# Expert-loop software pipeline of the FFN deepened by one step across the Scalar, Vector and Tensor engines

A Trainium2 kernel in raw Bass, reviewed for correctness before it was run.

## The reference

~~~python
import numpy as np
import jax
import jax.numpy as jnp
def _softmax(x, axis=-1):
    return jax.nn.softmax(x, axis=axis)
def _gelu(x):
    return jax.nn.gelu(x, approximate=True)
def _silu(x):
    return jax.nn.silu(x)
def _sigmoid(x):
    return jax.nn.sigmoid(x)
def _layernorm(x, axis=-1, eps=1e-05):
    m = jnp.mean(x, axis=axis, keepdims=True)
    v = jnp.var(x, axis=axis, keepdims=True)
    return (x - m) / jnp.sqrt(v + eps)
def _scatter_add(tgt, idx, src, axis=0):
    return tgt.at[idx].add(src)
def _segment_sum(src, seg, n):
    return jax.ops.segment_sum(src, seg, n)
kernel_name = 'mk_xattn_ffn_d1_seqx_r8_073fe8'
def setup_inputs(seed: int=0):
    np.random.seed(seed)
    _w = jnp.asarray
    def _rec_inputs():
        import jax
        import jax.numpy as jnp
        _rk = jax.random.key(seed)
        x = 7.22e-05 + 1 * jax.random.normal(jax.random.fold_in(_rk, 1), (8, 128, 256), jnp.float32)
        _lenS = 128 - jax.random.randint(jax.random.fold_in(_rk, 7), (8,), 0, max(1, 128 // 4) + 1, jnp.int32)
        _lenS2 = 128 - jax.random.randint(jax.random.fold_in(_rk, 8), (8,), 0, max(1, 128 // 4) + 1, jnp.int32)
        _ctx_512P = jax.random.normal(jax.random.fold_in(_rk, 11), (8, 16, 64), jnp.float32)
        _ctx_512c = jax.random.dirichlet(jax.random.fold_in(_rk, 511), 0.3 * jnp.ones((16,), jnp.float32), (8, 128))
        _ctx_512t = jnp.einsum('bsk,bkd->bsd', _ctx_512c, _ctx_512P)
        _ctx_512t = _ctx_512t * jax.lax.rsqrt(jnp.mean(jnp.square(_ctx_512t)) + 1e-12) * 0.953939
        ctx_512 = -0.000514642 + 1.00011 * (_ctx_512t + 0.3 * jax.random.normal(jax.random.fold_in(_rk, 611), (8, 128, 64), jnp.float32))
        return (x, ctx_512)
    x, ctx_512 = _rec_inputs()
    def _L0_xattn_setup():
        import jax, jax.numpy as jnp
        import numpy as np
        B, S, H, NH, L = (2, 256, 256, 16, 64)
        HD = H // NH
        key = jax.random.key(seed)
        k1, k2, k3, k4, k5 = jax.random.split(key, 5)
        scale = 0.02
        return {'q': jax.random.normal(k1, (B, S, H), dtype=jnp.float32), 'latent_kv': jax.random.normal(k2, (B, S, L), dtype=jnp.float32), 'Wq': jax.random.normal(k3, (H, H), dtype=jnp.float32) * scale, 'Wkv_expand': jax.random.normal(k4, (2 * H, L), dtype=jnp.float32) * scale, 'Wout': jax.random.normal(k5, (H, H), dtype=jnp.float32) * scale}
    _L0_xattn_all = _L0_xattn_setup()
    _L0_xattn_in = {k: v for k, v in _L0_xattn_all.items() if k in ('Wq', 'Wkv_expand', 'Wout')}
    del _L0_xattn_all
    def _L0_ffn_setup():
        import jax, jax.numpy as jnp
        import numpy as np
        TOP_K = 2
        SCALING = 2.0
        key = jax.random.key(seed)
        ks = jax.random.split(key, 10)
        B, S, H, I, E, R = (1, 64, 256, 128, 8, 16)
        w = 1.0 / np.sqrt(H)
        inp = {'x': jax.random.normal(ks[0], (B, S, H), jnp.float32), 'gate_weight': jax.random.normal(ks[1], (E, H), jnp.float32) * w, 'gate_lora_A': jax.random.normal(ks[2], (R, H), jnp.float32) * 0.02, 'gate_lora_B': jax.random.normal(ks[3], (E, R), jnp.float32) * 0.02, 'gate_up_proj': jax.random.normal(ks[4], (E, H, 2 * I), jnp.float32) * w, 'down_proj': jax.random.normal(ks[5], (E, I, H), jnp.float32) * (1.0 / np.sqrt(I)), 'gup_lora_A': jax.random.normal(ks[6], (E, R, H), jnp.float32) * 0.02, 'gup_lora_B': jax.random.normal(ks[7], (E, 2 * I, R), jnp.float32) * 0.02, 'down_lora_A': jax.random.normal(ks[8], (E, R, I), jnp.float32) * 0.02, 'down_lora_B': jax.random.normal(ks[9], (E, H, R), jnp.float32) * 0.02}
        return inp
    _L0_ffn_all = _L0_ffn_setup()
    _L0_ffn_in = {k: v for k, v in _L0_ffn_all.items() if k in ('gate_weight', 'gate_lora_A', 'gate_lora_B', 'gate_up_proj', 'down_proj', 'gup_lora_A', 'gup_lora_B', 'down_lora_A', 'down_lora_B')}
    del _L0_ffn_all
    return {'x': x, 'ctx_512': ctx_512, 'L0_xattn_Wq': _L0_xattn_in['Wq'], 'L0_xattn_Wkv_expand': _L0_xattn_in['Wkv_expand'], 'L0_xattn_Wout': _L0_xattn_in['Wout'], 'L0_ffn_gate_weight': _L0_ffn_in['gate_weight'], 'L0_ffn_gate_lora_A': _L0_ffn_in['gate_lora_A'], 'L0_ffn_gate_lora_B': _L0_ffn_in['gate_lora_B'], 'L0_ffn_gate_up_proj': _L0_ffn_in['gate_up_proj'], 'L0_ffn_down_proj': _L0_ffn_in['down_proj'], 'L0_ffn_gup_lora_A': _L0_ffn_in['gup_lora_A'], 'L0_ffn_gup_lora_B': _L0_ffn_in['gup_lora_B'], 'L0_ffn_down_lora_A': _L0_ffn_in['down_lora_A'], 'L0_ffn_down_lora_B': _L0_ffn_in['down_lora_B']}
def reference(x, ctx_512, L0_xattn_Wq, L0_xattn_Wkv_expand, L0_xattn_Wout, L0_ffn_gate_weight, L0_ffn_gate_lora_A, L0_ffn_gate_lora_B, L0_ffn_gate_up_proj, L0_ffn_down_proj, L0_ffn_gup_lora_A, L0_ffn_gup_lora_B, L0_ffn_down_lora_A, L0_ffn_down_lora_B):
    import jax
    import jax.numpy as jnp
    def _L0_xattn_ref(q, latent_kv, Wq, Wkv_expand, Wout):
        import jax, jax.numpy as jnp
        import numpy as np
        B, S, H, NH, L = (2, 256, 256, 16, 64)
        HD = H // NH
        b, sq, _ = q.shape
        sk = latent_kv.shape[1]
        qp = q @ Wq.T
        kv = latent_kv @ Wkv_expand.T
        k, v = jnp.split(kv, 2, axis=-1)
        qh = qp.reshape(b, sq, NH, HD).transpose(0, 2, 1, 3)
        kh = k.reshape(b, sk, NH, HD).transpose(0, 2, 1, 3)
        vh = v.reshape(b, sk, NH, HD).transpose(0, 2, 1, 3)
        inv_sqrt_d = 1.0 / jnp.sqrt(jnp.float32(HD))
        scores = jnp.einsum('bhqd,bhkd->bhqk', qh, kh) * inv_sqrt_d
        causal = jnp.tril(jnp.ones((sq, sk), dtype=bool))
        scores = jnp.where(causal, scores, jnp.finfo(scores.dtype).min)
        attn = jax.nn.softmax(scores, axis=-1)
        out = jnp.einsum('bhqk,bhkd->bhqd', attn, vh)
        out = out.transpose(0, 2, 1, 3).reshape(b, sq, H)
        return out @ Wout.T
    def _L0_ffn_ref(x, gate_weight, gate_lora_A, gate_lora_B, gate_up_proj, down_proj, gup_lora_A, gup_lora_B, down_lora_A, down_lora_B):
        import jax, jax.numpy as jnp
        import numpy as np
        TOP_K = 2
        SCALING = 2.0
        B, S, H = x.shape
        xf = x.reshape(-1, H)
        gate_delta = SCALING * (gate_lora_B @ gate_lora_A)
        router_logits = xf @ gate_weight.T + xf @ gate_delta.T
        probs = jax.nn.softmax(router_logits.astype(jnp.float32), axis=-1)
        routing_weights, selected = jax.lax.top_k(probs, TOP_K)
        routing_weights = routing_weights / routing_weights.sum(-1, keepdims=True)
        routing_weights = routing_weights.astype(xf.dtype)
        gup = jnp.einsum('th,eho->teo', xf, gate_up_proj)
        gup = gup + SCALING * jnp.einsum('ter,eor->teo', jnp.einsum('th,erh->ter', xf, gup_lora_A), gup_lora_B)
        gates, h = jnp.split(gup, 2, axis=-1)
        h = jax.nn.silu(gates) * h
        out = jnp.einsum('tei,eih->teh', h, down_proj)
        out = out + SCALING * jnp.einsum('ter,ehr->teh', jnp.einsum('tei,eri->ter', h, down_lora_A), down_lora_B)
        out_sel = jnp.take_along_axis(out, selected[:, :, None], axis=1)
        y = jnp.einsum('tkh,tk->th', out_sel, routing_weights)
        return y.reshape(B, S, H)
    x = x + _L0_xattn_ref(_layernorm(x, axis=-1), ctx_512, L0_xattn_Wq, L0_xattn_Wkv_expand, L0_xattn_Wout)
    x = x + _L0_ffn_ref(_layernorm(x, axis=-1), L0_ffn_gate_weight, L0_ffn_gate_lora_A, L0_ffn_gate_lora_B, L0_ffn_gate_up_proj, L0_ffn_down_proj, L0_ffn_gup_lora_A, L0_ffn_gup_lora_B, L0_ffn_down_lora_A, L0_ffn_down_lora_B)
    return x
_drawn_inputs = setup_inputs
def setup_inputs(seed=0):
    import zlib
    import numpy as np
    out = dict(_drawn_inputs(seed))
    spreads = {}
    factors = {'L0_xattn_Wq': 24.096, 'L0_ffn_down_lora_A': 3.872, 'L0_ffn_down_lora_B': 3.886}
    for name, (base, spread) in spreads.items():
        noise = np.random.default_rng([zlib.crc32(name.encode()), seed]).standard_normal(out[name].shape)
        drawn = base * np.exp(spread * noise) if base else spread * noise
        out[name] = jnp.asarray(drawn.astype(out[name].dtype))
    for name, factor in factors.items():
        out[name] = (out[name] * factor).astype(out[name].dtype)
    return out
~~~

## The kernel before

This version passed the check below.

Parts that the change does not touch are left out, as marked.

~~~python
import concourse.bass as bass
from concourse import mybir
from contextlib import ExitStack
F32 = mybir.dt.float32
F32R = mybir.dt.float32r
BF16 = mybir.dt.bfloat16
ALU = mybir.AluOpType
ACT = mybir.ActivationFunctionType
AX = mybir.AxisListType
def cross_attention_moe_kernel(nc, x, ctx_kv, Wq, Wkv, Wout, gate_w, gate_A, gate_B,
                               gate_up, down, gup_A, gup_B, down_A, down_B, out):
    P = 128
    B, S, H = x.shape
    L = ctx_kv.shape[2]
    HD = 16
    NH = H // HD
    E = gate_w.shape[0]
    R = gate_A.shape[0]
    I = down.shape[1]
    HC = H // P
    NT = B
    GT = 4
    NG = NT // GT
    GN = GT * P
    NC = NH // 4
    VW = HD + 1
    SLOTS_Q = (0, 0, 0, 1, 1, 2)
    SLOTS_K = (0, 1, 2, 0, 1, 0)
    NS = len(SLOTS_Q)
    KS = NS * HD
    KM = KS + 3
    SCALE = 0.25
    LORA = 2.0
    EPS = 1e-5
    MASKED = -2.0 ** 127
    ONE_ONE = 1.00193786621093750
    ORDER = (2, 3, 0, 1)
    ROUTER_AT = GT + 1
    HEAD_AT = lambda i: i % HC * (NH // HC) + i // HC
    NM = (HC + 1) * E // 2
    EARLY = 6
    MERGE_BANK = lambda n: (3, 3, 4, 3, 4, 5)[n] if n < EARLY else (4, 6)[n % 2]
    MERGE_STEPS = (NM - EARLY) // 2
    ctx = ExitStack()
    with ctx:
        def sb(name, shape, dt=F32):
            return ctx.enter_context(nc.sbuf_tensor(name, shape, dt))
        def sem(name):
            return ctx.enter_context(nc.semaphore(name))
# ... lines 50 to 120 left out
        w_parts = sb("w_parts", [P, GT, 3, E], BF16)
        wT = sb("wT", [3 * E, NG, GN], BF16)
        pick = sb("pick", [3 * E, E, P], BF16)
        dnA_bd = raw[:, :].rearrange("p (e n) -> p e n", e=E)
        with nc.sbuf_tensor("upA_bd", [P, E, H], F32) as upA_bd:
# ... lines 126 to 128 left out
        with ExitStack() as early:
            def sbe(name, shape, dt=F32):
                return early.enter_context(nc.sbuf_tensor(name, shape, dt))
# ... lines 132 to 137 left out
        qk_dram = nc.dram_tensor("qk_parts", (2, NT, 3, HD, NH // HC, HC, P), BF16, kind="Internal").ap()
        bank = [ctx.enter_context(nc.psum_tensor(f"bank{i}", [P, 512], F32)) for i in range(8)]
        X2_BANK = lambda t: (bank[7][:, HC * P:2 * HC * P] if t < NT - 1 else bank[5][:, 0:HC * P])\
            .rearrange("p (a n) -> p a n", a=HC)
        QK_BANK = lambda j: bank[(5, 6, 7, 2)[j]]
        QK_PART = lambda j, t: parts[:, j // HC, t, :, j % HC, :]
        def merge_slice(w_up, w_dn, n):
            if n < HC * E // 2:
                c, e0 = divmod(2 * n, E)
                return w_up[:, c, e0:e0 + 2, :]
            e0 = 2 * n - HC * E
            return w_dn[:, e0:e0 + 2, :]
        ld = {n: sem("ld_" + n) for n in ("x0", "x1", "ctx", "wq", "wkv", "wo", "gate", "upA", "upB",
                                          "dnA", "dnB", "up", "dn")}
        stack_loaded = [sem(f"stack_loaded{i}") for i in range(3)]
# ... lines 153 to 166 left out
        def _(sp):
            for g in range(NG):
                if g == 0:
                    sp.dma_start(x_sb[:, 0:GT, :], x_v[:, 0:GT, :]).then_inc(ld["x0"], 16)
# ... lines 171 to 181 left out
            sp.dma_start(wo_raw[:, :, :], Wout.rearrange("(c p) h -> p c h", p=P)).then_inc(ld["wo"], 16)
            sp.dma_start(gw_raw[:, :], gate_w).then_inc(ld["gate"], 16)
            sp.dma_start(ga_raw[:, :], gate_A).then_inc(ld["gate"], 16)
            sp.dma_start(gb_raw[:, :], gate_B).then_inc(ld["gate"], 16)
            for c in range(HC):
                sp.dma_start(up_w[:, c, :, :], gate_up.rearrange("e (c p) o -> c p e o", p=P)[c]).then_inc(ld["up"], 16)
# ... lines 188 to 216 left out
            for b in range(NT):
# ... lines 218 to 221 left out
                if b + 3 < NT:
                    load_stack(b + 3)
            for g in range(NG):
                for k in range(2):
                    sp.wait_ge(S_("out_ready"), 2 * g + k + 1)
                    t0 = g * GT + 2 * k
                    sp.dma_start(out_v[:, t0:t0 + 2, :], x_sb[:, t0:t0 + 2, :]).then_inc(S_("stored"), 16)
            sp.wait_ge(S_("stored"), 16 * 2 * NG)
        @block.gpsimd
        def _(pool):
# ... lines 232 to 283 left out
            def merge_low(n):
                if n == 0:
                    pool.wait_ge(S_("k_written"), 16 * 3 * NG)
                    pool.wait_ge(S_("q_written"), 16 * 3 * NG)
                    pool.wait_ge(S_("k_part3"), 2 * NG)
                    pool.wait_ge(S_("q_part3"), 2 * NG)
                    pool.wait_ge(S_("v_proj"), 2 * NG)
                    pool.wait_ge(S_("q_proj"), 2 * NG)
                pool.wait_ge(S_("highs_ready"), n + 1)
                pool.tensor_tensor(merge_slice(up_lo, dn_lo, n), merge_slice(up_w, dn_w, n),
# ... lines 294 to 314 left out
        def _(act):
# ... lines 316 to 331 left out
            for ic in range(HC):
                high(wqT_hi[:, ic, :].rearrange("p (a d h) -> p a h d", a=HC, d=HD),
                     bank[2][:, ic * H:(ic + 1) * H].rearrange("p (a h d) -> p a h d", a=HC, d=HD), "wq_hi_ready", SCALE)
            for g in range(NG):
                act.wait_ge(S_("c_T"), g + 1)
                if g:
# ... lines 338 to 366 left out
                act.wait_ge(S_("merged"), n + 1)
                high(merge_slice(up_hi, dn_hi, n), merge_slice(up_w, dn_w, n), "highs_ready")
            def copy_logits(g, bk):
                act.wait_ge(S_("lgT_ready"), g + 1)
                high(lgT[:, :], bk[0:E, :], "lgT_copied")
            def exp_logits(g):
                act.wait_ge(S_("lsub_ready"), g + 1)
                act.activation(lexp[:, :, :], lsub[:, :, :], ACT.Exp).then_inc(S_("lexp_ready"), 1)
            def copy_weights(g, bk):
                act.wait_ge(S_("wT_ready"), g + 1)
                act.activation(wT[:, g, :], bk[0:3 * E, 0:GN // 2].bitcast(BF16), ACT.Copy).then_inc(S_("wT_copied"), 1)
            def mT_copy(b):
                act.wait_ge(S_("mT_ready"), b + 1)
                if b:
                    act.wait_ge(m_loaded[(b - 1) % 2], 16 * ((b - 1) // 2 + 1))
                act.activation(mT[:, :], bank[6][0:3 * NH, HC * P:HC * P + P // 2].bitcast(BF16), ACT.Copy).then_inc(S_("mT_copied"), 1)
            def exp_chunk(b, c):
                act.wait_ge(S_("sT_ready"), NC * b + c + 1)
                if b >= 2 and c == 0:
                    act.wait_ge(S_("pv_done"), b - 1)
                act.activation(probsT[:, b % 2, 4 * c:4 * c + 4, :].rearrange("p h n -> p (h n)"),
                               bank[2 + c % 2][:, :], ACT.Exp).then_inc(S_("exp_done"), 1)
            def silu_step(n):
                act.wait_ge(S_("gate_ready"), n + 1)
                if n >= 2:
                    act.wait_ge(S_("gated_ready"), n - 1)
                act.activation(silu[:, n % 2, :], bank[n % 2][:, :], ACT.Silu).then_inc(S_("silu_ready"), 1)
            def x2T_high(t):
                act.wait_ge(S_("x2_T"), t + 1)
                high(xT_hi[:, :, t * P:(t + 1) * P], X2_BANK(t), "x2T_hi")
            for n in range(EARLY // 2):
                merge_high(n)
            mT_copy(0)
            exp_chunk(0, 0)
            exp_chunk(0, 1)
            merge_high(EARLY - 3)
            merge_high(EARLY - 2)
            for b in range(NT + 1):
                if b >= 1:
                    act.wait_ge(S_("pv_done"), b)
                    if b >= 2:
                        act.wait_ge(S_("on_ready"), b - 1)
                    high(oT_sb[:, :, :].rearrange("p a n -> p (a n)"), bank[4][:, :], "oT_copied")
                if b == ROUTER_AT + 3:
                    copy_weights(0, bank[4])
                if b < NT:
                    exp_chunk(b, 2)
                if b + 1 < NT:
                    mT_copy(b + 1)
                if b < NT:
                    exp_chunk(b, 3)
                if b >= 2:
                    x2T_high(b - 2)
                if b == ROUTER_AT + 1:
                    exp_logits(0)
                if b >= 1:
                    act.wait_ge(S_("o_T"), b)
                    if b >= 2:
                        act.wait_ge(S_("o_out"), b - 1)
                    high(oT_hi[:, :, :].rearrange("p a n -> p (a n)"), bank[6][:, 0:HC * P], "oT_hi_ready")
                if b == 0:
                    merge_high(EARLY - 1)
                if b < MERGE_STEPS:
                    merge_high(EARLY + 2 * b)
                if b + 1 < NT:
                    exp_chunk(b + 1, 0)
                    exp_chunk(b + 1, 1)
                if 1 <= b <= MERGE_STEPS:
                    merge_high(EARLY + 2 * b - 1)
                if b == ROUTER_AT:
                    copy_logits(0, bank[6])
                if b == NT - 1:
                    act.wait_ge(S_("lows_ready"), NM)
                    silu_step(0)
            silu_step(1)
            for n in range(NG * E):
                k = n % 2
                act.wait_ge(S_("h_ready"), n + 1)
                if n >= 2:
                    act.wait_ge(S_("down_done"), n - 1)
                high(h_hi[:, k, :], h_f[:, k, :], "h_hi_ready")
                if n + 2 < NG * E:
                    silu_step(n + 2)
                if n == 0:
                    x2T_high(NT - 1)
                if n == 2:
                    copy_logits(1, bank[5])
                if n == 3:
                    exp_logits(1)
                if n == 5:
                    copy_weights(1, bank[5])
        @block.vector
        def _(dve):
            step = [0]
            def link(ins):
                step[0] += 1
                ins.then_inc(S_("dve_chain"), 1)
                dve.wait_ge(S_("dve_chain"), step[0])
            def low(out_, in_, hi, done, scale=1.0):
                dve.scalar_tensor_tensor(out=out_, in0=in_, scalar=scale, in1=hi.bitcast(F32), op0=ALU.mult,
                                         op1=ALU.subtract).then_inc(S_(done), 1)
            def norm_stats(which, t, done, src=None):
                link(dve.bn_stats(stats[:, which, t, :], x_sb[:, t, :]))
                dve.bn_aggr(mv[:, which, t, :], stats[:, which, t, :]).then_inc(S_(done), 1)
            def normalise(which, t, out_, done):
                dve.tensor_scalar(out_, x_sb[:, t, :], mv[:, which, t, 0:1], rstd[:, which, t:t + 1],
                                  ALU.subtract, ALU.mult).then_inc(S_(done), 1)
            def normalise_group(g):
                dve.wait_ge(S_("rstd1_ready"), g + 1)
                if g:
                    dve.wait_ge(S_("x_T"), HC * g)
                for t in range(GT):
                    normalise(0, g * GT + t, xhat[:, t, :], "xhat_ready")
            dve.memset(wkv_lo[L:P, :].bitcast(F32), 0.0).then_inc(S_("wkv_zero"), 1)
            dve.memset(wr_hi[:, :, :].bitcast(F32), 0.0).then_inc(S_("wr_zero"), 1)
            dve.memset(wr_lo[:, :, :].bitcast(F32), 0.0).then_inc(S_("wr_zero"), 1)
            def group_stats(g):
                dve.wait_ge(ld[f"x{g}"], 16)
                for t in range(g * GT, (g + 1) * GT):
                    norm_stats(0, t, "mv1_ready")
            def input_lows(g):
                dve.wait_ge(S_("cT_hi"), g + 1)
                low(cT[L:P, :], bank[4][L:P, :], cT[L:P, :], "cT_lo")
                for ic in range(HC):
                    dve.wait_ge(S_("xT_hi_ready"), HC * g + ic + 1)
                    low(xT_lo[:, ic, xT_src(g)], bank[ic][:, :], xT_hi[:, ic, xT_src(g)], "xT_lo_ready")
            def remainder(g, i):
                j = ORDER[i]
                dve.wait_ge(S_("part1"), 4 * g + i + 1)
                if g:
                    if i < HC:
                        dve.wait_ge(S_("k_part3"), HC * (g - 1) + i + 1)
                    else:
                        dve.wait_ge(S_("q_part3"), HC * (g - 1) + i - HC + 1)
                dve.tensor_tensor(rest[:, i, :].rearrange("p (t n) -> p t n", t=GT),
                                  QK_BANK(j)[:, :].rearrange("p (t n) -> p t n", t=GT), QK_PART(j, 0), ALU.subtract)\
                    .then_inc(S_("rest_ready"), 1)
            def q_third_part(g, i):
                dve.wait_ge(S_("part2"), 4 * g + i + 1)
                dve.tensor_tensor(QK_PART(ORDER[i], 2), rest[:, i, :].rearrange("p (t n) -> p t n", t=GT),
                                  QK_PART(ORDER[i], 1), ALU.subtract).then_inc(S_("q_part3"), 1)
            def merge(n):
                if n == 0:
                    dve.wait_ge(ld["up"], 32)
                if n == HC * E // 2:
                    dve.wait_ge(ld["dn"], 16)
                dve.wait_ge(S_("lora_product"), n + 1)
                w = merge_slice(up_w, dn_w, n)
                dve.tensor_tensor(w, bank[MERGE_BANK(n)][:, :].rearrange("p (e n) -> p e n", e=2), w, ALU.add)\
                    .then_inc(S_("merged"), 1)
            group_stats(0)
            dve.wait_ge(S_("wkv_hi_ready"), 2)
            for a in range(HC):
                cols = slice(a * P, (a + 1) * P)
                low(wkv_lo[0:L, cols].rearrange("p (d h) -> p h d", d=HD),
                    bank[3][0:L, cols].rearrange("p (h d) -> p h d", d=HD),
                    wkv_hi[0:L, cols].rearrange("p (d h) -> p h d", d=HD), "wkv_lo_ready")
# ... lines 524 to 557 left out
            def max_chunk(b, c):
                dve.wait_ge(S_("s_ready"), NC * b + c + 1)
                dve.reduce_max(m_sb[:, b % 2, 4 * c:4 * c + 4], bank[c % 2][:, :].rearrange("p (h n) -> p h n", h=4), AX.X)\
                    .then_inc(S_("max_done"), 1)
            def h_low(n):
                k = n % 2
                dve.wait_ge(S_("h_hi_ready"), n + 1)
# ... lines 565 to 604 left out
            def add_residual(g):
                dve.wait_ge(S_("down_done"), (g + 1) * E)
                for k in range(2):
                    t0 = g * GT + 2 * k
                    dve.tensor_tensor(x_sb[:, t0:t0 + 2, :], bank[6 + k][:, :].rearrange("p (t n) -> p t n", t=2),
                                      x_sb[:, t0:t0 + 2, :], ALU.add).then_inc(S_("out_ready"), 1)
            def gate(n):
                k = n % 2
                if n == 0:
# ... lines 614 to 616 left out
                dve.tensor_tensor(gated[:, k, :], bank[2 + k][:, :], silu[:, k, :], ALU.mult).then_inc(S_("gated_ready"), 1)
            def weigh(n):
                k = n % 2
                dve.wait_ge(S_("gated_ready"), n + 1)
                dve.wait_ge(S_("weight_ready"), n + 1)
                dve.tensor_tensor(h_f[:, k, :], bank[4][:, :], gated[:, k, :], ALU.mult).then_inc(S_("h_ready"), 1)
            for c in range(NC):
                max_chunk(0, c)
            max_parts(0)
            merge(EARLY - 3)
            max_chunk(1, 0)
            max_chunk(1, 1)
            max_chunk(1, 2)
            max_chunk(1, 3)
            merge(EARLY - 2)
            dve.wait_ge(S_("router_consts"), 1)
            def x2_normalise(t):
                dve.wait_ge(S_("rstd2_ready"), t + 1)
                if t:
                    dve.wait_ge(S_("x2_T"), t)
                normalise(1, t, x2hat[:, :], "x2hat_ready")
            def x2T_low(t):
                dve.wait_ge(S_("x2T_hi"), t + 1)
                low(xT_lo[:, :, t * P:(t + 1) * P], X2_BANK(t), xT_hi[:, :, t * P:(t + 1) * P], "x2T_lo")
            on = bank[5][:, :].rearrange("p (h w) -> p h w", h=NH)
            def softmax_denominators(b):
                dve.wait_ge(S_("on_ready"), b + 1)
                dve.reciprocal(r_den[:, :], on[:, :, HD]).then_inc(S_("r_den_ready"), 1)
            def softmax_divide(b):
                dve.wait_ge(S_("r_den_ready"), b + 1)
                dve.tensor_tensor(o_nat[:, :, :], on[:, :, 0:HD], r_den[:, :, None].to_broadcast([P, NH, HD]), ALU.mult)\
                    .then_inc(S_("o_nat_ready"), 1)
            for b in range(NT + 1):
                if b + 1 < NT:
                    max_parts(b + 1)
                if b == 0:
                    q_third_part(1, 2)
                    q_third_part(1, 3)
                    merge(EARLY - 1)
                if b >= 2:
                    x2_normalise(b - 2)
                if b >= 1:
                    softmax_denominators(b - 1)
                    softmax_divide(b - 1)
                if b == NT:
                    gate(0)
                if b == ROUTER_AT + 1:
                    route_logits(0, bank[1])
                if b < MERGE_STEPS:
                    merge(EARLY + 2 * b)
                if b >= 2:
                    x2T_low(b - 2)
                if b + 2 < NT:
                    max_chunk(b + 2, 0)
                if 1 <= b <= NT:
                    dve.wait_ge(S_("oT_hi_ready"), b)
                    low(oT_lo[:, :, :].rearrange("p a n -> p (a n)"), bank[6][:, 0:HC * P],
                        oT_hi[:, :, :].rearrange("p a n -> p (a n)"), "oT_lo_ready")
                if b + 2 < NT:
                    max_chunk(b + 2, 1)
                    max_chunk(b + 2, 2)
                if 1 <= b <= NT:
                    t = b - 1
                    if b == ROUTER_AT + 1:
                        route_choose(0)
                    if b == ROUTER_AT + 2:
                        route_weights(0)
                    if b == NT:
                        weigh(0)
                    dve.wait_ge(S_("o_out"), b)
                    dve.tensor_tensor(x_sb[:, t, :], bank[7][:, 0:H], x_sb[:, t, :], ALU.add).then_inc(S_("x1_ready"), 1)
                    if b == NT:
                        h_low(0)
                    dve.wait_ge(S_("x1_ready"), b)
                    norm_stats(1, t, "mv2_ready")
                if b < MERGE_STEPS:
                    merge(EARLY + 2 * b + 1)
                if b + 2 < NT:
                    max_chunk(b + 2, 3)
            for n in range(NG * E):
                g, e = divmod(n, E)
                k = n % 2
                if n:
                    weigh(n)
                if n + 1 < NG * E:
                    gate(n + 1)
                if n == 1:
                    x2T_low(NT - 1)
                if n == E:
                    add_residual(0)
                if n:
                    h_low(n)
                if n == 0:
                    x2_normalise(NT - 1)
                if n == 3:
                    route_logits(1, bank[5])
                    route_choose(1)
                if n == 4:
                    route_weights(1)
            add_residual(1)
        @block.tensor
        def _(pe):
            def products(out_, pairs, done=None, start=True, stop=True, **kw):
                for i, (a, m) in enumerate(pairs):
                    last = pe.matmul(out_, a, m, start=start and i == 0, stop=stop and i == len(pairs) - 1, **kw)
                if done:
                    last.then_inc(S_(done), 1)
            def transpose_twice(out_, in_):
                pe.transpose(out_[0:L, :], in_, ident[:, :])
                return pe.matmul(out_[L:P, :], in_, ident[:, :], start=True, stop=True)
            pe.wait_ge(S_("ident_made"), 1)
            pe.wait_ge(ld["wkv"], 16)
            for oc in range(2 * HC):
                last = transpose_twice(bank[3][:, oc * P:(oc + 1) * P], wkv_raw[:, oc, :])
            last.then_inc(S_("wkv_T"), 1)
            def context_T(g):
                if g == 0:
                    pe.wait_ge(ld["ctx"], 16)
                else:
                    pe.wait_ge(S_("v_ready"), 2 * g)
                for t in range(GT):
                    last = transpose_twice(bank[4][:, t * P:(t + 1) * P], ctx_sb[:, g * GT + t, :])
                last.then_inc(S_("c_T"), 1)
            def x_T(g):
                pe.wait_ge(S_("xhat_ready"), GT * (g + 1))
                if g:
                    pe.wait_ge(S_("xT_lo_ready"), HC * g)
                for ic in range(HC):
                    for t in range(GT):
                        last = pe.transpose(bank[ic][:, t * P:(t + 1) * P], xhat[:, t, ic * P:(ic + 1) * P], ident[:, :])
                    last.then_inc(S_("x_T"), 1)
            def kv_proj(g):
                pe.wait_ge(S_("wkv_lo_ready"), HC + 1)
                pe.wait_ge(S_("wkv_zero"), 1)
                pe.wait_ge(S_("wkv_hi_ready"), 2)
                pe.wait_ge(S_("wq_lo_ready"), HC * HC)
                pe.wait_ge(S_("cT_lo"), g + 1)
                if g:
                    pe.wait_ge(S_("rest_ready"), 4 * g)
                    pe.wait_ge(S_("v_ready"), 2 * g)
                for oc in range(HC):
                    cols = slice(oc * P, (oc + 1) * P)
                    products(QK_BANK(HC + oc)[:, :], [(wkv_hi[:, cols], cT[:, :]), (wkv_lo[:, cols], cT[:, :])], "k_proj")
                if g:
                    pe.wait_ge(S_("merged"), 1)
                for k in range(2):
                    for t in range(2):
                        tok = slice((2 * k + t) * P, (2 * k + t + 1) * P)
                        products(bank[3 + k][:, t * H:(t + 1) * H],
                                 [(cT[:, tok], wkv_hi[:, H:2 * H]), (cT[:, tok], wkv_lo[:, H:2 * H])],
                                 "v_proj" if t else None)
            def q_proj(g):
                pe.wait_ge(S_("xT_lo_ready"), HC * (g + 1))
                for oc in range(HC):
                    cols = slice(oc * P, (oc + 1) * P)
                    products(QK_BANK(oc)[:, :],
                             [(w[:, ic, cols], xt[:, ic, xT_src(g)]) for ic in range(HC)
                              for w, xt in ((wqT_hi, xT_hi), (wqT_hi, xT_lo), (wqT_lo, xT_hi))], "q_proj")
            pe.wait_ge(ld["wq"], 16)
            for ic in range(HC):
                for oc in range(HC):
                    last = pe.transpose(bank[2][:, ic * H + oc * P:ic * H + (oc + 1) * P],
                                        wq_raw[:, oc, ic * P:(ic + 1) * P], ident[:, :])
            last.then_inc(S_("wq_T"), 1)
            context_T(0)
            x_T(0)
            kv_proj(0)
            q_proj(0)
            x_T(1)
            context_T(1)
            pe.wait_ge(ld["gate"], 48)
            pe.wait_ge(S_("v_ready"), 2)
            pe.transpose(bank[3][0:R, 0:E], gb_raw[:, :], ident[0:E, 0:E]).then_inc(S_("gb_T"), 1)
# ... lines 790 to 797 left out
            def lora_product(n):
# ... lines 799 to 801 left out
                if n == 1:
                    pe.wait_ge(S_("v_ready"), 2 * NG)
                if n in (3, 4, 6):
                    pe.wait_ge(S_("merged"), {3: 2, 4: 3, 6: 5}[n])
                if n == 5:
                    pe.wait_ge(S_("rest_ready"), 4 * NG)
                if n == 7:
                    pe.wait_ge(S_("mT_copied"), 2)
                if n == HC * E // 2:
                    pe.wait_ge(S_("dnA_spread"), 1)
                for k in range(2):
                    out_ = bank[MERGE_BANK(n)][:, k * H:(k + 1) * H]
                    if n < HC * E // 2:
                        c, e0 = divmod(2 * n, E)
                        pair = (upA_bd[:, e0 + k, c * P:(c + 1) * P], loraBT[:, 0, :])
                    else:
# ... lines 818 to 821 left out
            pe.wait_ge(ld["wo"], 16)
            pe.wait_ge(S_("xT_lo_ready"), HC * NG)
            for ic in range(HC):
                for oc in range(HC):
# ... lines 826 to 835 left out
            def s_chunk(b, c):
                n = NC * b + c
                if c == 0:
                    pe.wait_ge(stack_loaded[b % 3], 16 * 6 * (b // 3 + 1))
                if b == 0 and c == 0:
                    pe.wait_ge(S_("wo_lo_ready"), 1)
                    pe.wait_ge(S_("wr_lo_ready"), 1)
# ... lines 843 to 864 left out
            def max_T(b):
                if b == 0:
                    pe.wait_ge(S_("rest_ready"), 4 * NG)
                if b > 2:
                    pe.wait_ge(S_("oT_lo_ready"), b - 2)
# ... lines 870 to 891 left out
            def gate_up_half(n, half, done):
                g, e = divmod(n, E)
                cols = slice(half * I, (half + 1) * I)
                products(bank[2 * half + n % 2][:, :],
                         [(w[:, ic, e, cols], xt[:, ic, xT_src(g)]) for ic in range(HC)
                          for w, xt in ((up_hi, xT_hi), (up_hi, xT_lo), (up_lo, xT_hi))], done)
            def gate_step(n):
                if n >= 2:
                    pe.wait_ge(S_("silu_ready"), n - 1)
                gate_up_half(n, 0, "gate_ready")
            def up_step(n):
                if n >= 2:
                    pe.wait_ge(S_("gated_ready"), n - 1)
                gate_up_half(n, 1, "up_ready")
            def weight_step(n):
                g, e = divmod(n, E)
                if e == 0:
                    pe.wait_ge(S_("wT_copied"), g + 1)
# ... lines 910 to 912 left out
            def down_step(n):
                g, e = divmod(n, E)
                k = n % 2
                pe.wait_ge(S_("h_lo_ready"), n + 1)
                if n == 0:
                    pe.wait_ge(S_("x1_ready"), NT)
                    pe.wait_ge(S_("x2T_lo"), NT - 1)
                if e == 0 and g:
                    pe.wait_ge(S_("out_ready"), 2 * g)
                for t in range(GT):
                    tok = slice(t * P, (t + 1) * P)
                    for i, (a, w) in enumerate(((h_hi, dn_hi), (h_hi, dn_lo), (h_lo, dn_hi))):
                        last = pe.matmul(bank[6 + t // 2][:, (t % 2) * H:(t % 2 + 1) * H], a[:, k, tok], w[:, e, :],
                                         start=e == 0 and t % 2 == 0 and i == 0, stop=e == E - 1 and i == 2,
                                         skip_group_check=True)
                last.then_inc(S_("down_done"), 1)
# ... lines 929 to 948 left out
            for b in range(NT + 1):
                if b == NT:
                    up_step(1)
                if b < NT:
                    sT_chunk(b, 2)
                    sT_chunk(b, 3)
                if b == NT - 1:
                    pe.wait_ge(S_("lows_ready"), NM)
                    pe.wait_ge(S_("lsub_ready"), 1)
                    gate_step(1)
                if b + 1 < NT:
                    max_T(b + 1)
                if 1 <= b <= NT:
                    pe.wait_ge(S_("oT_copied"), b)
                    if b == 1:
                        pe.wait_ge(S_("merged"), EARLY)
                    for c in range(4):
                        last = pe.transpose(bank[5][:, c * P:(c + 1) * P], oT_sb[:, c, :], ident[:, :])
                    last.then_inc(S_("on_ready"), 1)
                if b < MERGE_STEPS:
                    lora_product(EARLY + 2 * b)
                if b >= 2:
                    x2_T(b - 2)
                if b == ROUTER_AT + 1:
                    pe.wait_ge(S_("max_done"), NC * NT)
                    lg_T(0, bank[1])
                if b == ROUTER_AT + 3:
                    w_T(0, bank[4])
                if b == NT:
                    weight_step(0)
                if b + 2 < NT:
                    s_chunk(b + 2, 0)
                if 1 <= b <= NT:
                    pe.wait_ge(S_("o_nat_ready"), b)
                    pe.wait_ge(S_("mT_copied"), min(b + 2, NT))
                    for ic in range(HC):
                        last = pe.transpose(bank[6][:, ic * P:(ic + 1) * P],
                                            o_nat[:, :, :].rearrange("p h d -> p (h d)")[:, ic * P:(ic + 1) * P], ident[:, :])
                    last.then_inc(S_("o_T"), 1)
                if b + 2 < NT:
                    s_chunk(b + 2, 1)
                    s_chunk(b + 2, 2)
                if b == NT - 2:
                    pe.wait_ge(S_("lows_ready"), E // 2 + 1)
                    pe.wait_ge(S_("max_done"), NC * NT)
                    gate_step(0)
                if b == NT - 1:
                    pe.wait_ge(S_("exp_done"), NC * NT)
                    up_step(0)
                if b == NT:
                    gate_step(2)
                if 1 <= b <= NT:
                    pe.wait_ge(S_("oT_lo_ready"), b)
                    if b >= 2:
                        pe.wait_ge(S_("x2T_lo"), b - 1)
                    products(bank[7][:, 0:H], [(a[:, ic, :], w[:, ic, :]) for ic in range(HC)
                                               for a, w in ((oT_hi, woT_hi), (oT_hi, woT_lo), (oT_lo, woT_hi))], "o_out")
                if b == ROUTER_AT:
                    lgT(0, bank[6])
                if b < MERGE_STEPS:
                    lora_product(EARLY + 2 * b + 1)
                if b + 2 < NT:
                    s_chunk(b + 2, 3)
                if b + 1 < NT:
                    sT_chunk(b + 1, 0)
                    sT_chunk(b + 1, 1)
                if b < NT:
                    if b < MERGE_STEPS:
                        pe.wait_ge(S_("merged"), EARLY + 2 * b + 1)
                    for i in range(NH):
                        if i % 4 == 0:
                            pe.wait_ge(S_("probs_ready"), NC * b + i // 4 + 1)
                        if i == 0 and b:
                            pe.wait_ge(S_("oT_copied"), b)
                        h = HEAD_AT(i)
                        c, j = divmod(h, 4)
                        last = pe.matmul(bank[4][32 * j:32 * j + VW, c * P:(c + 1) * P], v_sb[:, b, h, :],
                                         probsT[:, b % 2, i, :], start=True, stop=True)
                    last.then_inc(S_("pv_done"), 1)
            for n in range(NG * E):
                if n + 2 < NG * E:
                    if n:
                        gate_step(n + 2)
                    up_step(n + 2)
                if n + 1 < NG * E and n != E - 1:
                    weight_step(n + 1)
                down_step(n)
                if n == E - 1:
                    weight_step(n + 1)
                if n == 0:
                    x2_T(NT - 1)
                if n == 1:
                    lgT(1, bank[5])
                if n == 2:
                    lg_T(1, bank[5])
                if n == 4:
                    w_T(1, bank[5])
_INS = ["x", "ctx_512", "L0_xattn_Wq", "L0_xattn_Wkv_expand", "L0_xattn_Wout", "L0_ffn_gate_weight",
        "L0_ffn_gate_lora_A", "L0_ffn_gate_lora_B", "L0_ffn_gate_up_proj", "L0_ffn_down_proj",
        "L0_ffn_gup_lora_A", "L0_ffn_gup_lora_B", "L0_ffn_down_lora_A", "L0_ffn_down_lora_B"]
_OUT = ((8, 128, 256), "float32")
def kernel(**inputs):
    import numpy as _np
    import concourse.bacc as _bacc
    from concourse import mybir as _mybir
    from concourse.bass_utils import run_bass_kernel_spmd as _run
    nc = _bacc.Bacc("TRN2", target_bir_lowering=False, num_devices=1)
    arrays, args = {}, []
    for name in _INS:
        a = _np.ascontiguousarray(inputs[name])
        arrays[f"in_{name}"] = a
        args.append(nc.dram_tensor(f"in_{name}", a.shape, _mybir.dt.from_np(a.dtype), kind="ExternalInput").ap())
    args.append(nc.dram_tensor("out_0", _OUT[0], _mybir.dt.from_np(_np.dtype(_OUT[1])), kind="ExternalOutput").ap())
    cross_attention_moe_kernel(nc, *args)
    r = _run(nc, [arrays], core_ids=[0])
    return r.results[0]["out_0"]
~~~

## The change

The sixteen expert steps of the FFN (`NG * E`) are re-pipelined so that each engine works further ahead of the down projection. The Scalar engine rounds `h` for step n+1 during trip n. The Vector engine gates and weighs step n+2 right after finishing the low part of step n+1. The Tensor engine issues gate, up and router-weight products for step n+2 before `down_step(n)`. The first steps are peeled out of the loops as a prologue, so that `down_step` should find its operands ready.

~~~diff
--- before.py
+++ after.py
@@ -438,15 +438,20 @@
                 if b == NT - 1:
                     act.wait_ge(S_("lows_ready"), NM)
                     silu_step(0)
             silu_step(1)
-            for n in range(NG * E):
+            def h_high(n):
                 k = n % 2
                 act.wait_ge(S_("h_ready"), n + 1)
                 if n >= 2:
                     act.wait_ge(S_("down_done"), n - 1)
                 high(h_hi[:, k, :], h_f[:, k, :], "h_hi_ready")
-                if n + 2 < NG * E:
+            h_high(0)
+            silu_step(2)
+            for n in range(NG * E):
+                if n + 1 < NG * E:
+                    h_high(n + 1)
+                if 0 < n < NG * E - 2:
                     silu_step(n + 2)
                 if n == 0:
                     x2T_high(NT - 1)
                 if n == 2:
@@ -692,21 +697,21 @@
                 if b < MERGE_STEPS:
                     merge(EARLY + 2 * b + 1)
                 if b + 2 < NT:
                     max_chunk(b + 2, 3)
+            weigh(1)
+            gate(2)
             for n in range(NG * E):
-                g, e = divmod(n, E)
-                k = n % 2
-                if n:
-                    weigh(n)
-                if n + 1 < NG * E:
-                    gate(n + 1)
-                if n == 1:
-                    x2T_low(NT - 1)
                 if n == E:
                     add_residual(0)
-                if n:
-                    h_low(n)
+                if n == 1:
+                    weigh(2)
+                    x2T_low(NT - 1)
+                if n + 1 < NG * E:
+                    h_low(n + 1)
+                if 0 < n < NG * E - 2:
+                    gate(n + 2)
+                    weigh(n + 2)
                 if n == 0:
                     x2_normalise(NT - 1)
                 if n == 3:
                     route_logits(1, bank[5])
@@ -1025,17 +1030,18 @@
                         last = pe.matmul(bank[4][32 * j:32 * j + VW, c * P:(c + 1) * P], v_sb[:, b, h, :],
                                          probsT[:, b % 2, i, :], start=True, stop=True)
                     last.then_inc(S_("pv_done"), 1)
             for n in range(NG * E):
-                if n + 2 < NG * E:
-                    if n:
-                        gate_step(n + 2)
+                if n == 0:
+                    up_step(2)
+                    weight_step(1)
+                elif n + 2 < NG * E:
+                    if n == 1:
+                        weight_step(2)
+                    gate_step(n + 2)
                     up_step(n + 2)
-                if n + 1 < NG * E and n != E - 1:
-                    weight_step(n + 1)
+                    weight_step(n + 2)
                 down_step(n)
-                if n == E - 1:
-                    weight_step(n + 1)
                 if n == 0:
                     x2_T(NT - 1)
                 if n == 1:
                     lgT(1, bank[5])
~~~

## The check

The check is the build for the chip, then a run in the instruction-level simulator with its race detector on. The run must end, and the outputs must be finite and agree with the reference within bounds. The ways it can end:

A. it passes
B. a data race: two accesses to the same memory (SBUF, PSUM or DRAM) that nothing orders, a PSUM bank conflict among them
C. a semaphore race: a wait that different increments can meet, or an increment or clear that is not ordered with a wait and can change what the wait sees
D. deadlock or hang: instructions wait on each other for ever, whether the build finds the cycle, the simulator stops, or the run times out
E. NaN or inf turns up in an output or on the way
F. wrong values: finite, but they differ from the reference by more than the check allows
G. a read of memory that was never written or still holds another tile's data, or an access out of bounds
H. the build refuses the kernel: no space, an operand or instruction that the hardware rules do not allow, or a check of the builder such as low-precision accumulation
I. the chip stops the program with an error

## The review, before the run

The change is meant only to reorder calls. Tiles, banks and semaphores stay the same, so the questions are whether each step still runs once per engine and whether the waits can still be met.

**Calls per step**
- ACT `h_high`: 0 before the loop, then n+1 for n = 0..14. All sixteen run.
- ACT `silu_step`: 0, 1 and 2 before the loop, then n+2 for n = 1..13, giving 3..15. All sixteen run.
- PE `up_step`: 0 and 1 earlier, 2 in trip 0, 3..15 in trips 1..13. `gate_step`: 0, 1, 2 earlier, then 3..15. Both are complete.
- PE `weight_step`: 0 earlier, 1 in trip 0, 2 and 3 in trip 1, then up to 15. Complete.
- DVE `weigh`: 0 at `b == NT`, 1 before the loop, 2 in trip 1, 3..15 in trips 1..13. Complete.
- DVE `h_low`: 0 at `b == NT`, then 1..15. Complete.
- DVE `gate`: 0 at `b == NT`, 2 before the loop, then n+2 for n = 1..13, giving 3..15. That is fifteen calls, and `gate(1)` is not among them.

The old loop issued `gate(1)` in trip 0 through `if n + 1 < NG * E: gate(n + 1)`. That line is gone. The new prologue is `weigh(1)` followed by `gate(2)`, and no other hunk adds the call.

**What the missing call does**
- `weigh(1)` starts with `dve.wait_ge(S_("gated_ready"), n + 1)`, so it needs 2.
- The visible increment of `gated_ready` is the `tensor_tensor` in `gate`, on the Vector engine itself. At this point only `gate(0)` has run, so the value is 1.
- The next increment would come from `gate(2)`, which sits behind the blocked wait in the same in-order stream. The Vector engine waits for itself.

**State when it stops**
- ACT passes `h_high(0)`. `silu_step(2)` needs `gated_ready` 1, which is met. It then stops in `h_high(1)` on `h_ready` 2, which only `weigh(1)` can supply.
- PE passes `up_step(2)`, which needs `gated_ready` 1. Trip 0 issues `up_step(2)`, `weight_step(1)`, `down_step(0)` as before. `x2_T(NT - 1)` follows and needs the last `x2hat`. The Vector engine writes that in `x2_normalise(NT - 1)`, behind the block.
- SP waits for `out_ready`, which `add_residual` never raises.

**Could something else fail sooner?**
- Names: `g`, `e` and `k` were dropped from the DVE loop, and nothing left in that body uses them. `h_high` is defined before use. The build has no new operand or shape to refuse.
- Races before the stop: `silu_step(2)` overwrites `silu[:, 0]` after `gated_ready` 1. `up_step(2)` overwrites `bank[2]` under the same wait. PE trip 0 has its old order. No new overlap appears.

**The rest of the schedule, if step 1 were gated**
- `h_f`: `weigh(n + 2)` overwrites the slot read by `h_high(n)` and `h_low(n)`. `h_low(n + 1)` precedes it and waits for `h_hi_ready`, so ACT's read is over.
- `h_hi`: `h_high(n)` keeps its wait `down_done >= n - 1`.
- Group change: `weight_step(8)` now falls in PE trip 6. `w_T(1, bank[5])` is in trip 4 and `copy_weights(1, bank[5])` in ACT trip 5, which needs only `h_ready` 7 first.
- `add_residual(0)` at DVE trip 8 needs `down_done` 8. PE reaches `down_step(7)` after `weight_step(9)`, and its visible inputs are produced by DVE trip 7. No second cycle was found.
- Numerics are unchanged.

The least trustworthy place is the DVE prologue `weigh(1)` / `gate(2)`. Its wait for 2 cannot be met with one increment made.

Chances: A 2%, B 1%, C 1%, D 93%, E 0.5%, F 1%, G 0.5%, H 0.5%, I 0.5%.

Forecast: D

## The result

The version deadlocked.

~~~text
DeadlockException: Deadlock detected!
simulate(): machine quiescent with 42 timeline(s) still parked — deadlock:
  core 0 I-1162: parked on SemWait { wait: SyncWait { sync_type: semaphore, id: 185, ant_name: Some("gated_ready"), wait_mode: sem_ge_imm, wait_value: Some(2), wait_reg: None }, receive_overhead_ns: 11 }
  core 0 I-172: parked on SemWait { wait: SyncWait { sync_type: semaphore, id: 124, ant_name: Some("out_ready"), wait_mode: sem_ge_imm, wait_value: Some(1), wait_reg: None }, receive_overhead_ns: 0 }
  core 0 I-2297: parked on DeviceAcquire { device: Engine { engine: PE, component: WAIT_STAGE }, role: OTHER, parts: DeviceParts { mask: 65535, mode: 0 } }
  core 0 I-2297: parked on SemWait { wait: SyncWait { sync_type: semaphore, id: 205, ant_name: Some("x2hat_ready"), wait_mode: sem_ge_imm, wait_value: Some(8), wait_reg: None }, receive_overhead_ns: 29 }
  core 0 I-2298: parked on DeviceAcquire { device: Engine { engine: PE, component: WAIT_STAGE }, role: OTHER, parts: DeviceParts { mask: 65535, mode: 0 } }
  core 0 I-2300: parked on DeviceAcquire { device: Engine { engine: PE, component: WAIT_STAGE }, role: OTHER, parts: DeviceParts { mask: 65535, mode: 0 } }
  core 0 I-2302: parked on DeviceAcquire { device: Engine { engine: PE, component: WAIT_STAGE }, role: OTHER, parts: DeviceParts { mask: 65535, mode: 0 } }
  core 0 I-2303: parked on DeviceAcquire { device: Engine { engine: PE, component: WAIT_STAGE }, role: OTHER, parts: DeviceParts { mask: 65535, mode: 0 } }
  core 0 I-2304: parked on DeviceAcquire { device: Engine { engine: PE, component: WAIT_STAGE }, role: OTHER, parts: DeviceParts { mask: 65535, mode: 0 } }
  core 0 I-2305: parked on DeviceAcquire { device: Engine { engine: PE, component: WAIT_STAGE }, role: OTHER, parts: DeviceParts { mask: 65535, mode: 0 } }
  core 0 I-2306: parked on DeviceAcquire { device: Engine { engine: PE, component: WAIT_STAGE }, role: OTHER, parts: DeviceParts { mask: 65535, mode: 0 } }
  core 0 I-2314: parked on DeviceAcquire { device: Engine { engine: PE, component: WAIT_STAGE }
~~~

## The repair

A later version passed the same check. Against the failing version:

~~~diff
--- before.py
+++ after.py
@@ -692,18 +692,19 @@
                     dve.tensor_tensor(x_sb[:, t, :], bank[7][:, 0:H], x_sb[:, t, :], ALU.add).then_inc(S_("x1_ready"), 1)
                     if b == NT:
                         h_low(0)
                     dve.wait_ge(S_("x1_ready"), b)
                     norm_stats(1, t, "mv2_ready")
                 if b < MERGE_STEPS:
                     merge(EARLY + 2 * b + 1)
                 if b + 2 < NT:
                     max_chunk(b + 2, 3)
+            gate(1)
             weigh(1)
             gate(2)
             for n in range(NG * E):
                 if n == E:
                     add_residual(0)
                 if n == 1:
                     weigh(2)
                     x2T_low(NT - 1)
                 if n + 1 < NG * E:
~~~

## Why

**The fault.** The change rewrote the Vector engine's expert loop and dropped the call that gated step 1. The old loop ran `if n + 1 < NG * E: gate(n + 1)`, so its trip 0 issued `gate(1)` and its trip 1 issued `weigh(1)` and then `gate(2)`. The new prologue is `weigh(1)` followed by `gate(2)`, and the loop body issues `gate(n + 2)` only for `0 < n < NG * E - 2`. With `gate(0)` at `b == NT`, the gate calls are 0, 2 and 3 to 15. That is fifteen calls, where `weigh` still runs sixteen times.

**Order on the Vector engine.**
1. `gate(0)` raises `gated_ready` to 1. `weigh(0)` and `h_low(0)` follow in the `b == NT` trip.
2. `weigh(1)` executes `dve.wait_ge(S_("gated_ready"), n + 1)`, which asks for 2.
3. The next instruction that could raise `gated_ready` is in `gate(2)`, the following line of the same stream.

The waiter comes first and the holder second on one in-order engine, so the count stays at 1.

**The tool's lines.** I-1162 is parked on `gated_ready` with value 2. Three sites in the printed code can ask for 2: `weigh(1)`, `silu_step(3)` and `up_step(3)`. The Scalar engine reaches `silu_step(3)` only after `h_high(1)`, which needs `h_ready` 2, and only `weigh(1)` gives that. The Tensor engine issues `up_step(3)` in trip 1, after trip 0's `x2_T(NT - 1)`. So I-1162 is `weigh(1)`.

I-2297 waits for `x2hat_ready` 8. `x2_normalise(b - 2)` runs for b = 2 to 8, which is seven increments. The eighth is `x2_normalise(NT - 1)` in trip 0 of the Vector loop, behind the stuck `weigh(1)`. This places the Tensor engine at `x2_T(NT - 1)`, after `down_step(0)`. The later ids parked on the PE `WAIT_STAGE` are consistent with work queued behind it.

I-172 waits for `out_ready` 1, which in the printed code is raised only in `add_residual`. The first call to that is in trip 8 of the same Vector loop.

**The repair.** It is one added line, `gate(1)`, placed before `weigh(1)`. It restores the sixteenth gate call and raises `gated_ready` to 2 ahead of the wait. The position matters: the same line after `weigh(1)` would leave the count at 1 when the wait is reached (not run).

This is a cure and not a silencing. The missing call is also the one that computes `gated[:, 1, :]` for step 1, which `weigh(1)` multiplies. Lowering the wait instead would have let `weigh(1)` read a product that was never formed (not run).

Nothing else changed in the repair. The rest of the re-pipelining on all three engines therefore stands in a version that passed.

**Not settled.** The printed list is cut off before all 42 timelines, and the Scalar engine's wait on `h_ready` is not among those shown. Its place comes from the code. Lines 614 to 616, inside `gate`, are left out, so its own waits cannot be read; the repaired run shows that `gate(1)` can complete where it now stands.

## On a chip

It would hang on a chip too, since the wait for `gated_ready` 2 precedes, on the same engine, every printed instruction that could raise it further. This rests on the code and on the Trainium skill: "TensorE: Matmul & The Clock Gate" describes VectorE's queue as strict FIFO, and "Debugging Trainium Hangs" lists an unsatisfiable set of semaphore waits as a cause of a hung kernel. No chip run is shown.

## The review in hindsight

The forecast was right, and so was the cause. The deciding step was to list every index each helper receives and to find "fifteen calls, and `gate(1)` is not among them". The review then compared `weigh(1)`'s value of 2 with the one increment made. It also placed the Tensor engine at `x2_T(NT - 1)` and SP on `out_ready`, and both appear in the tool's output.

One side remark is too strong. The review says `copy_weights(1, bank[5])` in ACT trip 5 "needs only `h_ready` 7 first". Before that call, the same trip issues `silu_step(7)`, which waits for `gate_ready` 8 and `gated_ready` 6. `h_high(6)` also waits for `down_done` 5. The conclusion survives, because `gate_step(7)` is in PE trip 5 and `down_step(4)` in PE trip 4. Both precede `weight_step(8)` in PE trip 6, and the repaired version passed with this order.

## What to carry to other kernels

When a software pipeline is deepened and its first steps are peeled, list for every helper the step numbers it is called with across prologue, loop and earlier code, and check that each number occurs exactly once. Then walk the prologue of each engine in order and compare each semaphore wait with the increments made so far. A wait whose count is still short and whose only remaining producer stands later in the same engine's in-order stream cannot be met, as `weigh(1)` before `gate(2)` shows.
